# A change to a kernel

A Trainium2 kernel in Tile for eight cores. Each change is traced through the code before it is run; then its result is given, and at the end why.

## The inputs

From the reference program:

~~~python
kernel_name = 'mk_prb_d1_jaxref_r8_6be1d0'
_drawn_inputs = setup_float32
def setup_float32(seed: int=0):
    np.random.seed(seed)
    _w = jnp.asarray
    def _L0_attn_setup():
        import jax, jax.numpy as jnp
        import numpy as np
        import math
        HIDDEN = 128
        HEADS = 16
        HEAD_DIM = HIDDEN // HEADS
        B, S = (2, 256)
        def _xavier(key, shape):
            fan_in, fan_out = (shape[1], shape[0])
            limit = math.sqrt(6.0 / (fan_in + fan_out))
            return jax.random.uniform(key, shape, jnp.float32, -limit, limit)
        key = jax.random.key(0)
        ks = jax.random.split(key, 5)
        x = jax.random.normal(ks[0], (B, S, HIDDEN), jnp.float32)
        Wq = _xavier(ks[1], (HIDDEN, HIDDEN))
        Wk = _xavier(ks[2], (HIDDEN, HIDDEN))
        Wv = _xavier(ks[3], (HIDDEN, HIDDEN))
        Wo = _xavier(ks[4], (HIDDEN, HIDDEN))
        bq = jnp.zeros((HIDDEN,), jnp.float32)
        bk = jnp.zeros((HIDDEN,), jnp.float32)
        bv = jnp.zeros((HIDDEN,), jnp.float32)
        bo = jnp.zeros((HIDDEN,), jnp.float32)
        return {'x': x, 'Wq': Wq, 'bq': bq, 'Wk': Wk, 'bk': bk, 'Wv': Wv, 'bv': bv, 'Wo': Wo, 'bo': bo}
    _L0_attn_in = _L0_attn_setup()
    def _L0_ffn_setup():
        import jax, jax.numpy as jnp
        import numpy as np
        key = jax.random.key(0)
        k1, k2, k3 = jax.random.split(key, 3)
        B, T, D, E = (4, 256, 128, 8)
        x = jax.random.normal(k1, (B, T, D), dtype=jnp.float32)
        gate_w = jax.random.normal(k2, (E, D), dtype=jnp.float32) * (1.0 / np.sqrt(D))
        bound = float(np.sqrt(6.0 / (D + D)))
        We = jax.random.uniform(k3, (E, D, D), dtype=jnp.float32, minval=-bound, maxval=bound)
        return {'x': x, 'gate_w': gate_w, 'We': We}
    _L0_ffn_in = _L0_ffn_setup()
    _d = {'L0_attn_x': _L0_attn_in['x'], 'L0_attn_Wq': _L0_attn_in['Wq'], 'L0_attn_bq': _L0_attn_in['bq'], 'L0_attn_Wk': _L0_attn_in['Wk'], 'L0_attn_bk': _L0_attn_in['bk'], 'L0_attn_Wv': _L0_attn_in['Wv'], 'L0_attn_bv': _L0_attn_in['bv'], 'L0_attn_Wo': _L0_attn_in['Wo'], 'L0_attn_bo': _L0_attn_in['bo'], 'L0_ffn_gate_w': _L0_ffn_in['gate_w'], 'L0_ffn_We': _L0_ffn_in['We']}
    _x0 = _d['L0_attn_x']
    _d['L0_attn_x'] = jax.random.normal(jax.random.fold_in(jax.random.key(0), 1), (32, 256, 128), dtype=_x0.dtype)
    del _x0
    return _d
def setup_float32(seed=0):
    import zlib
    import numpy as np
    out = dict(_drawn_inputs(seed))
    spreads = {'L0_attn_bq': (0.0, 0.582),
     'L0_attn_bk': (0.0, 0.8),
     'L0_attn_bv': (0.0, 0.1),
     'L0_attn_bo': (0.0, 0.1)}
    factors = {}
    for name, (base, spread) in spreads.items():
        noise = np.random.default_rng([zlib.crc32(name.encode()), seed]).standard_normal(out[name].shape)
        drawn = base * np.exp(spread * noise) if base else spread * noise
        out[name] = jnp.asarray(drawn.astype(out[name].dtype))
    for name, factor in factors.items():
        out[name] = (out[name] * factor).astype(out[name].dtype)
    return out
def setup_inputs():
    return {k: jnp.asarray(v).astype(jnp.bfloat16) for k, v in setup_float32(0).items()}
~~~

## The kernel

This version passes the check below.

~~~python
import numpy as np
import ml_dtypes
from concourse import mybir
import concourse.bass as bass
from concourse.libnrt import (
    PhysicalAddress,
    get_dma_mask_from_physical,
    logical_to_physical_core_id,
)
BF = mybir.dt.bfloat16
F32 = mybir.dt.float32
AF = mybir.ActivationFunctionType
OP = mybir.AluOpType
AX = mybir.AxisListType
NEG = -1e30
def input_shard_spec():
    return {"L0_attn_x": (("core_a", "core_b", "hbm"), None, None)}
def bc(ap, axis, n):
    ap = ap.unsqueeze(axis)
    shape = list(ap.shape)
    shape[axis] = n
    return ap.to_broadcast(shape)
def constants():
    p = np.arange(128)
    ident = np.eye(128)
    r = p % 32
    col = np.arange(128)
    maskl = (r[:, None] == (col % 32)[None, :]).astype(np.float64)
    nat = 2 * (r % 16) + r // 16
    maskr = np.where(nat[:, None] > nat[None, 0:32], NEG, 0.0)
    kmask = ((p[:, None] % 32) // 8 == np.arange(128)[None, :] // 32).astype(np.float64)
    vmask = (p[:, None] // 32 == np.arange(4)[None, :]).astype(np.float64)
    selbo = np.zeros((128, 128))
    selbo[8, :] = 1.0
    ones = np.ones((128, 128))
    parts = dict(ident=ident, maskl=maskl, maskr=maskr, kmask=kmask,
                 vmask=vmask, selbo=selbo, ones=ones)
    off, o = {}, 0
    for k, v in parts.items():
        off[k] = (o, o + v.shape[1])
        o += v.shape[1]
    blob = np.concatenate(list(parts.values()), axis=1).astype(ml_dtypes.bfloat16)
    return blob, off
CHUNKS = [[0, 4], [1, 3], [2, 5, 6, 7]]
PIECES = {0: [(0, 128)], 1: [(32, 32), (64, 64)], 2: [(64, 64)], 3: [(96, 32)]}
def kernel(tc, ins, outs):
    nc = tc.nc
    x = ins["L0_attn_x"]
    out = outs[0]
    blob, off = constants()
    blob_d = nc.inline_tensor(blob.view(np.uint8), name="cblob").bitcast(BF)
    NB = blob.shape[1]
    scale = float(1.0 / np.sqrt(8.0))
    nc.scalar.preload_act_table_set("natural_log_exp_and_others")
    wscr = nc.dram_tensor("wscr", [64, 128], BF)
    with tc.sbuf_pool(name="sb", bufs=1) as sb, tc.sbuf_pool(name="eb", bufs=6) as eb, \
            tc.psum_pool(name="ps", bufs=1) as ps:
        def T(shape, dt, name):
            return sb.tile(shape, dt, name=name)
        xt = T([128, 4, 2, 128], BF, "xt")
        cb = T([128, NB], BF, "cb")
        rows = T([9, 128], BF, "rows")
        w4 = T([128, 4, 128], BF, "w4")
        we = T([128, 8, 128], BF, "we")
        C = {k: cb[:, a:b] for k, (a, b) in off.items()}
        bcol = T([128, 4], BF, "bcol")
        def xload(b0, b1):
            nc.sync.dma_start(out=xt[:, b0:b1].rearrange("p b t d -> p b (t d)"),
                              in_=x[b0:b1].rearrange("b (p t) d -> p b (t d)", t=2))
        def wload(i, n):
            nc.sync.dma_start(out=w4[:, i], in_=ins["L0_attn_" + n][:, :])
        def loads():
            for i, n in enumerate(["bq", "bk"]):
                nc.gpsimd.dma_start(out=bcol[:, i:i + 1], in_=ins["L0_attn_" + n][:].unsqueeze(1))
            xload(0, 1)
            nc.sync.dma_start(out=cb[:], in_=blob_d[:, :])
            wload(1, "Wk")
            wload(0, "Wq")
            xload(1, 4)
            wload(2, "Wv")
            nc.sync.dma_start(out=rows[0:8, :], in_=ins["L0_ffn_gate_w"][:, :])
            wload(3, "Wo")
            nc.sync.dma_start(out=we[:], in_=ins["L0_ffn_We"][:, :, :].rearrange("e d m -> d e m"))
            nc.gpsimd.dma_start(out=bcol[:, 2:3], in_=ins["L0_attn_bv"][:].unsqueeze(1))
            nc.gpsimd.dma_start(out=rows[8:9, :], in_=ins["L0_attn_bo"][:].unsqueeze(0))
        SA = ps.tile([128, 3, 512], F32, name="SA")
        SB = ps.tile([128, 2, 512], F32, name="SB")
        AVt = ps.tile([128, 512], F32, name="AV")
        AV = AVt[:, 0:288].rearrange("p (t s j e) -> p t s j e", t=2, s=4, j=4)
        MI = ps.tile([128, 512], F32, name="MI")
        FV = ps.tile([128, 512], F32, name="FV")
        MIb = MI[:].bitcast(BF).rearrange("p (a b) -> p a b", b=128)
        FVb = FV[:].bitcast(BF).rearrange("p (a b) -> p a b", b=128)
        SBb = SB[:].rearrange("p a b -> p (a b)").bitcast(BF).rearrange("p (a b) -> p a b", b=128)
        stats = T([128, 8, 6], F32, "stats")
        mv = T([128, 8, 2], F32, "mv")
        lnv = T([128, 8], F32, "lnv")
        rstd = T([128, 8], F32, "rstd")
        nm = T([128, 8], F32, "nm")
        epsc = T([128, 1], F32, "epsc")
        xn = T([128, 8, 128], BF, "xn")
        xT = T([128, 8, 128], BF, "xT")
        xnT = T([128, 4, 8, 2, 16], BF, "xnT")
        wT = T([128, 4, 128], BF, "wT")
        gT = T([128, 8], BF, "gT")
        gc = T([128, 8], F32, "gc")
        ghl = T([128, 16], BF, "ghl")
        bT = T([128, 4], F32, "bT")
        bqs = T([128, 1], F32, "bqs")
        bvb = T([128, 128], BF, "bvb")
        QT = T([128, 4, 256], BF, "QT")
        KT = T([128, 4, 8, 32], BF, "KT")
        Kz = T([128, 4, 8, 128], BF, "Kz")
        Vc = T([128, 4, 32, 9], BF, "Vc")
        Vx = T([128, 4, 32, 4, 9], BF, "Vx")
        vm = T([128, 4], F32, "vm")
        at = T([128, 4, 2, 128], BF, "at")
        attnT = T([128, 4, 256], BF, "attnT")
        rec = T([128, 4, 2, 16], F32, "rec")
        xc = T([128, 4, 256], F32, "xc")
        cbc = T([128, 128], F32, "cbc")
        wbt = T([128, 8, 8, 128], BF, "wbt")
        xs = T([128, 8, 8, 128], BF, "xs")
        yo = T([128, 4, 256], BF, "yo")
        recv = T([128, 8, 4, 256], BF, "recv")
        mm = nc.tensor.matmul
        def ln_bn(*bs):
            for b in bs:
                for t in range(2):
                    nc.vector.bn_stats(stats[:, 2 * b + t], xt[:, b, t])
        def ln_aggr(*bs):
            for b in bs:
                for t in range(2):
                    nc.vector.bn_aggr(mv[:, 2 * b + t], stats[:, 2 * b + t])
        def ln_rstd(b0, b1):
            s = slice(2 * b0, 2 * b1)
            nc.scalar.activation(lnv[:, s], mv[:, s, 1], AF.Ln, bias=epsc[:], scale=1.0)
            nc.scalar.activation(rstd[:, s], lnv[:, s], AF.Exp, scale=-0.5)
        def ln_xn(b):
            for i in (2 * b, 2 * b + 1):
                nc.vector.tensor_scalar(xn[:, i], xt[:, b, i % 2], mv[:, i, 0:1], rstd[:, i:i + 1],
                                        OP.subtract, OP.mult)
        def ln_xn_pool(b0, b1):
            sl = slice(2 * b0, 2 * b1)
            nc.gpsimd.tensor_scalar(nm[:, sl], mv[:, sl, 0], -1.0, 0.0, OP.mult, OP.add)
            for i in range(2 * b0, 2 * b1):
                nc.gpsimd.tensor_scalar(xn[:, i], xt[:, i // 2, i % 2], nm[:, i:i + 1], rstd[:, i:i + 1],
                                        OP.add, OP.mult)
        def x_t(b0, b1):
            for i in range(2 * (b1 - b0)):
                nc.tensor.transpose(FVb[:, i], xt[:, b0 + i // 2, i % 2], C["ident"])
        def x_ev(b0, b1):
            nc.scalar.activation(xT[:, 2 * b0:2 * b1], FVb[:, 0:2 * (b1 - b0)], AF.Copy)
        def xn_t(b):
            for t in range(2):
                nc.tensor.transpose(MIb[:, t], xn[:, 2 * b + t], C["ident"])
        def xn_ev(b):
            nc.vector.tensor_copy(xnT[:, b].rearrange("d k t p -> d t k p"),
                                  MIb[:, 0:2].rearrange("d t (k p) -> d t k p", p=16))
        def wtr(i, j):
            for k in range(i, j):
                nc.tensor.transpose(SBb[:, k], w4[:, k], C["ident"])
        def wev(i, j, eng=None):
            if eng is None:
                nc.scalar.activation(wT[:, i:j], SBb[:, i:j], AF.Copy)
            else:
                eng.tensor_copy(wT[:, i:j], SBb[:, i:j])
        def wo_t():
            nc.tensor.transpose(FVb[:, 0], w4[:, 3], C["ident"])
        def wo_ev():
            nc.vector.tensor_copy(wT[:, 3], FVb[:, 0])
        def bias():
            nc.vector.tensor_copy(bT[:, 0:2], bcol[:, 0:2])
            nc.vector.tensor_scalar(bqs[:], bT[:, 0:1], scale, None, OP.mult)
        def wgate_t():
            nc.tensor.transpose(FVb[:, 7, 0:8], rows[0:8, :], C["ident"][0:8, 0:8])
        def wgate_c():
            nc.vector.tensor_copy(gT[:], FVb[:, 7, 0:8])
        def wgate_m():
            mm(FV[:, 472:480], lhsT=C["ones"], rhs=gT[:], start=True, stop=True, skip_group_check=True)
        GD = [
            lambda: nc.vector.scalar_tensor_tensor(gc[:], FV[:, 472:480], -1.0 / 128.0, gT[:], OP.mult, OP.add),
            lambda: nc.vector.tensor_copy(ghl[:, 0:8], gc[:]),
            lambda: nc.vector.tensor_tensor(ghl[:, 8:16], gc[:], ghl[:, 0:8], OP.subtract),
        ]
        def qk_mm(b):
            r = xnT[:, b].rearrange("d k t p -> d (k t p)")
            mm(MI[:, 256:512], lhsT=wT[:, 1], rhs=r, start=True, stop=True)
            mm(MI[:, 0:256], lhsT=wT[:, 0], rhs=r, start=True, stop=True)
        def k_ev(b):
            nc.vector.tensor_scalar(KT[:, b].rearrange("d k p -> d (k p)"), MI[:, 256:512],
                                    bT[:, 1:2], None, OP.add)
        def q_ev(b):
            nc.scalar.activation(QT[:, b], MI[:, 0:256], AF.Identity, bias=bqs[:], scale=scale)
        def kz(b, ks, eng=None):
            o = Kz[:, b].rearrange("p k (j c) -> p k j c", j=4)
            km = C["kmask"].rearrange("p (j c) -> p j c", j=4)
            n = len(range(8)[ks])
            (eng or nc.vector).tensor_tensor(o[:, ks], bc(KT[:, b, ks], 2, 4), bc(km, 1, n), OP.mult)
        def v_ps(b):
            return AVt if b == 0 else MI
        def v_mm(b):
            P = v_ps(b)
            wv = wT[:, 2].rearrange("d (s j e) -> d j s e", s=4, j=4)
            for kb in range(8):
                l = xnT[:, b, kb].rearrange("d t p -> d (t p)")
                for j in range(4):
                    mm(P[32 * j:32 * j + 32, 32 * kb:32 * kb + 32], lhsT=l, rhs=wv[:, j],
                       start=(kb == 0), stop=(kb == 7), skip_group_check=True)
        def v_ev(b):
            nc.vector.tensor_copy(Vc[:, b, :, 0:8], v_ps(b)[:, 0:256].rearrange("p (a e) -> p a e", e=8))
        def v_x(b, nd):
            for j in range(4):
                eng = nc.vector if j < nd else nc.gpsimd
                eng.tensor_scalar(Vx[:, b, :, j], Vc[:, b], vm[:, j:j + 1], 1.0, OP.mult, OP.mult)
        def gates_mm():
            for i in range(8):
                for h in range(2):
                    mm(FV[:, 384 + 8 * i:392 + 8 * i], lhsT=xT[:, i], rhs=ghl[:, 8 * h:8 * h + 8],
                       start=(i == 0 and h == 0), stop=(h == 1), skip_group_check=True)
        z = FV[:, 384:448].rearrange("p (a e) -> p a e", e=8)
        top = T([128, 8, 8], F32, "top")
        dz = T([128, 8, 8], F32, "dz")
        sel = T([128, 8, 8], F32, "sel")
        ez = T([128, 8, 8], F32, "ez")
        sm = T([128, 8], F32, "sm")
        rs = T([128, 8], F32, "rs")
        wb = T([128, 8, 8], BF, "wb")
        wts = T([64, 128], BF, "wts")
        V = nc.vector
        def g_max():
            for i in range(8):
                V.max(top[:, i], z[:, i])
        G1 = [
            lambda: V.tensor_tensor(dz[:], z, bc(top[:, :, 0], 2, 8), OP.subtract),
            lambda: V.tensor_tensor(sel[:], z, bc(top[:, :, 1], 2, 8), OP.is_ge),
            lambda: V.tensor_tensor(dz[:], dz[:], bc(rstd[:], 2, 8), OP.mult),
        ]
        def g_exp():
            nc.scalar.activation(ez[:], dz[:], AF.Exp)
        G2 = [
            lambda: V.tensor_tensor(ez[:], ez[:], sel[:], OP.mult),
            lambda: V.tensor_reduce(sm[:], ez[:], AX.X, OP.add),
            lambda: V.reciprocal(rs[:], sm[:]),
            lambda: V.tensor_tensor(wb[:], ez[:], bc(rs[:], 2, 8), OP.mult),
        ]
        def wtrans():
            nc.tensor.transpose(FVb[0:64, 6], wb[:].rearrange("p a e -> p (a e)"), C["ident"])
        def wtrans_ev():
            V.tensor_copy(wts[:], FVb[0:64, 6])
            nc.sync.dma_start(out=wscr[:, :], in_=wts[:])
            for h in range(4):
                nc.sync.dma_start(
                    out=wbt[:, 2 * h:2 * h + 2].rearrange("p a e q -> p (a e q)"),
                    in_=wscr[16 * h:16 * h + 16, :].rearrange("a q -> (a q)").partition_broadcast(128))
        def xscale(i, eng=None):
            (eng or nc.vector).tensor_tensor(xs[:, i].rearrange("d e (k p) -> d e k p", p=16),
                                             bc(xnT[:, i // 2, :, i % 2], 1, 8),
                                             wbt[:, i].rearrange("d e (k p) -> d e k p", p=16), OP.mult)
        def resid():
            mm(FV[:, 256:384], lhsT=bvb[:], rhs=wT[:, 3], start=True, stop=False)
            mm(FV[:, 256:384], lhsT=C["selbo"][0:9, :], rhs=rows[:], start=False, stop=True)
        def bvb_():
            nc.vector.tensor_copy(bvb[:], bcol[:, 2:3].to_broadcast([128, 128]))
        def cbc_ev():
            nc.vector.tensor_copy(cbc[:], FV[:, 256:384])
        def resid_x(b):
            nc.gpsimd.tensor_tensor(xc[:, b].rearrange("p (t d) -> p t d", t=2), xt[:, b],
                                    bc(cbc[:], 1, 2), OP.add)
        def fill_mm(g, chunks):
            st = (SA, SB)[g % 2]
            m = len(chunks)
            os_ = [0] * m
            depth = max(len(CHUNKS[c]) for (_, c, _) in chunks)
            for n in range(depth):
                for i, (b, c, s) in enumerate(chunks):
                    if n >= len(CHUNKS[c]):
                        continue
                    kb = CHUNKS[c][n]
                    W = 256 - 32 * kb
                    R = slice(32 * s, 32 * s + 32)
                    mm(st[:, i, os_[i]:os_[i] + W], lhsT=Kz[R, b, kb], rhs=QT[R, b, 32 * kb:256],
                       start=(n == 0), stop=False, skip_group_check=True)
                for i, (b, c, s) in enumerate(chunks):
                    if n >= len(CHUNKS[c]):
                        continue
                    R = slice(32 * s, 32 * s + 32)
                    mm(st[:, i, os_[i]:os_[i] + 32], lhsT=C["maskl"][R, :], rhs=C["maskr"][R, :],
                       start=False, stop=True, skip_group_check=True)
                    os_[i] += 256 - 32 * CHUNKS[c][n]
            return None
        def fill_exp(g, chunks, es):
            st = (SA, SB)[g % 2]
            m = len(chunks)
            es[g] = eb.tile([128, 3, 384], BF, name="e")
            nc.scalar.activation(es[g][:, 0:m], st[:, 0:m, 0:384], AF.Exp)
        def av(chunk, ei):
            b, c, s = chunk
            o = 0
            for kb in CHUNKS[c]:
                for qb in range(kb, 8):
                    p0 = 32 * (qb % 4)
                    q = o + 32 * (qb - kb)
                    mm(AV[p0:p0 + 32, qb // 4, s], lhsT=ei[:, q:q + 32], rhs=Vx[:, b, 4 * kb + s],
                       start=(s == 0 and kb == 0 and qb < 4), stop=False, skip_group_check=True)
                o += 256 - 32 * kb
        def norm(b):
            a = AVt[:, 0:288].rearrange("p (t h e) -> p t h e", t=2, e=9)
            nc.vector.reciprocal(rec[:, b], a[:, :, :, 8])
            for t in range(2):
                nc.vector.tensor_tensor(at[:, b, t].rearrange("p (h e) -> p h e", e=8), a[:, t, :, 0:8],
                                        bc(rec[:, b, t], 2, 8), OP.mult)
        def attnt(b):
            for t in range(2):
                nc.tensor.transpose(MIb[:, t], at[:, b, t], C["ident"])
        def attn_ev(b):
            nc.vector.tensor_copy(attnT[:, b].rearrange("d (t k p) -> d k t p", t=2, p=16),
                                  MIb[:, 0:2].rearrange("d a (k t p) -> d (a k) t p", t=2, p=16))
        def ffn(b, ts=(0, 1)):
            for t in ts:
                i = 2 * b + t
                o = FV[:, 256 + 128 * t:384 + 128 * t]
                for e in range(8):
                    mm(o, lhsT=xs[:, i, e], rhs=we[:, e], start=(t == 0 and e == 0), stop=False,
                       skip_group_check=True)
        def wo(b):
            for t in range(2):
                o = FV[:, 256 + 128 * t:384 + 128 * t]
                mm(o, lhsT=attnT[:, b, 128 * t:128 * t + 128], rhs=wT[:, 3],
                   start=False, stop=True, skip_group_check=True)
        def yo_ev(b):
            nc.vector.tensor_tensor(yo[:, b], FV[:, 256:512], xc[:, b], OP.add)
        stream = [(b, c, s) for b in range(4) for c in range(3) for s in range(4)]
        fills, i = [], 0
        while i < 48:
            m = 3 if len(fills) % 2 == 0 else 2
            fills.append(stream[i:i + m])
            i += m
        es = {}
        hold = []
        left = [12] * 4
        def both(*fns):
            return list(fns)
        L = lambda f, *a: (lambda: f(*a))
        A8 = slice(0, 8)
        WARM = 6
        BG = {
            0: [L(v_mm, 0), L(xn_t, 1), L(wgate_m), L(ln_bn, 3), L(ln_aggr, 2, 3), L(v_ev, 0), GD[0], L(xn_ev, 1), GD[1],
                L(v_x, 0, 2), GD[2]],
            1: [L(ln_rstd, 2, 4), L(qk_mm, 1), L(gates_mm), L(k_ev, 1), L(g_max), L(kz, 1, A8)] + G1,
            2: [L(q_ev, 1), L(ln_xn_pool, 2, 4)],
            3: [L(g_exp), L(v_mm, 1), L(wo_t), G2[0], L(v_ev, 1), G2[1], L(wo_ev), G2[2], L(bvb_), G2[3], L(v_x, 1, 0)],
            4: [L(xn_t, 2), L(xn_ev, 2)],
            5: [L(wtrans), L(qk_mm, 2), L(wtrans_ev), L(k_ev, 2), L(kz, 2, A8), L(resid), L(cbc_ev), L(resid_x, 0)],
            6: [L(q_ev, 2), L(norm, 0)],
            7: [L(v_mm, 2), L(v_ev, 2), L(v_x, 2, 0), L(resid_x, 1)],
            8: [L(attnt, 0), L(attn_ev, 0)],
            9: [L(xn_t, 3), L(xn_ev, 3)],
            10: [L(qk_mm, 3), L(k_ev, 3), L(kz, 3, A8), L(xscale, 0), L(resid_x, 2)],
            11: [L(q_ev, 3), L(norm, 1), L(xscale, 1), L(xscale, 3, nc.gpsimd)],
            12: [L(v_mm, 3), L(ffn, 0, (0,)), L(v_ev, 3), L(v_x, 3, 2), L(xscale, 2)],
            13: [L(ffn, 0, (1,)), L(wo, 0), L(yo_ev, 0), L(attnt, 1), L(attn_ev, 1), L(xscale, 4)],
            14: [L(ffn, 1, (0,)), L(xscale, 5), L(resid_x, 3), L(xscale, 7, nc.gpsimd)],
            15: [L(ffn, 1, (1,)), L(wo, 1), L(yo_ev, 1), L(xscale, 6)],
            16: [L(norm, 2), L(ffn, 2, (0,))],
            17: [L(attnt, 2), L(attn_ev, 2), L(ffn, 2, (1,)), L(wo, 2), L(yo_ev, 2)],
            18: [L(ffn, 3, (0,)), L(ffn, 3, (1,))],
        }
        norm_at = {6: 0, 11: 1, 16: 2}
        def flush(normed):
            while hold:
                ch, ei = hold[0]
                if ch[0] > 0 and left[ch[0] - 1] == 0 and (ch[0] - 1) not in normed:
                    return
                hold.pop(0)
                av(ch, ei)
                left[ch[0]] -= 1
        with tc.manual_schedule():
            loads()
            nc.gpsimd.memset(epsc[:], 1e-5)
            nc.gpsimd.memset(Vc[:, :, :, 8:9], 1.0)
            nc.gpsimd.tensor_copy(vm[:], C["vmask"])
            outer = tc.collective(replica_groups=[list(range(8))], shared_outs=[recv[:]], sems=4)
            cc = outer.__enter__()
            dm = T([128, 512], BF, "dm")
            nc.vector.memset(dm[:], 0.5)
            for i in range(WARM):
                mm(AVt[:], lhsT=dm[:, 0:128], rhs=dm[:], start=True, stop=True)
            def warm(n):
                for _ in range(n):
                    mm(AVt[:, 288:512], lhsT=dm[:, 0:128], rhs=dm[:, 0:224], start=False, stop=True,
                       skip_group_check=True)
            ln_bn(0)
            ln_aggr(0)
            ln_rstd(0, 1)
            bias()
            x_t(0, 1)
            x_ev(0, 1)
            wtr(0, 2)
            wev(0, 2)
            ln_xn(0)
            xn_t(0)
            xn_ev(0)
            x_t(1, 4)
            x_ev(1, 4)
            qk_mm(0)
            warm(6)
            wgate_t()
            ln_bn(1)
            k_ev(0)
            q_ev(0)
            ln_aggr(1)
            kz(0, slice(0, 8, 4))
            ln_rstd(1, 2)
            wtr(2, 3)
            warm(3)
            fill_mm(0, fills[0])
            kz(0, slice(1, 4))
            wgate_c()
            kz(0, slice(5, 8), nc.gpsimd)
            ln_xn_pool(1, 2)
            wev(2, 3, nc.vector)
            ln_bn(2)
            for g, ch in enumerate(fills):
                fill_exp(g, ch, es)
                if g + 1 < len(fills):
                    fill_mm(g + 1, fills[g + 1])
                if g > 0:
                    hold.extend((c, es[g - 1][:, i]) for i, c in enumerate(fills[g - 1]))
                if g >= 2:
                    flush([b for gg, b in norm_at.items() if gg < g])
                for fn in BG.get(g, []):
                    fn()
                if g not in norm_at:
                    warm(4 if g < 2 else 2)
            hold.extend((c, es[len(fills) - 1][:, i]) for i, c in enumerate(fills[-1]))
            flush([0, 1, 2])
            norm(3)
            attnt(3)
            attn_ev(3)
            wo(3)
            yo_ev(3)
        if True:
            ov = out[:, :, :].rearrange("(r b) (p t) d -> p r b (t d)", b=4, t=2)
            for arm in tc.SwitchCoreId([mybir.EngineType.Pool, mybir.EngineType.SP], n=256):
                rank = arm.logical % 8
                me = logical_to_physical_core_id(arm.logical, arm.node_id_4)
                base = arm.logical - rank
                root = logical_to_physical_core_id(base, arm.node_id_4)
                pa = PhysicalAddress.from_phys(root, node_id=arm.node_id_4)
                if rank == 0:
                    masks = [get_dma_mask_from_physical(
                        logical_to_physical_core_id(base + r, arm.node_id_4), root) for r in range(1, 8)]
                    total = sum(bin(m).count("1") for m in masks)
                    cc.wait_entry_barrier(synchronizes=[recv[:]])
                    for b in range(4):
                        nc.sync.dma_start(out=ov[:, 0, b], in_=yo[:, b])
                        cc.wait_inc(cc.sems[b], total, acquire=[recv[:, 1:8, b]])
                        nc.sync.dma_start(out=ov[:, 1:8, b], in_=recv[:, 1:8, b])
                else:
                    mask = get_dma_mask_from_physical(me, root)
                    for b in range(4):
                        cc.remote_dma(recv[:, rank, b], yo[:, b], remote_sem=cc.sems[b], pid=pa.pnc,
                                      routing_id=pa.rid, dma_engine_mask=mask)
        outer.__exit__(None, None, None)
~~~

## The check

Each version is built for the chip and then run in the instruction-level simulator with its race detector on. The run must end, and the outputs must be finite and agree with the reference within bounds. A version can fail by a data race, a semaphore race, a deadlock, NaN or inf, wrong values, a read of memory that it has not written, or a refusal by the build. The simulator fills memory that was never written with NaN and refuses most reads of bytes that still belong to an earlier tile. Tile gives a tile its slot at its first write; tiles of one tag take their slots in the order in which the code first writes them, while other ready work may be reordered; a deadlock over slots is found when the kernel is built.

## Change 1, to the kernel above

~~~diff
--- before.py
+++ after.py
@@ -28,12 +28,15 @@
     maskl = (r[:, None] == (col % 32)[None, :]).astype(np.float64)
     nat = 2 * (r % 16) + r // 16
     maskr = np.where(nat[:, None] > nat[None, 0:32], NEG, 0.0)
+    maskp = np.zeros((128, 384))
+    for c in (0, 96, 160, 192, 288, 352):
+        maskp[:, c:c + 32] = maskr
     kmask = ((p[:, None] % 32) // 8 == np.arange(128)[None, :] // 32).astype(np.float64)
     vmask = (p[:, None] // 32 == np.arange(4)[None, :]).astype(np.float64)
     selbo = np.zeros((128, 128))
     selbo[8, :] = 1.0
     ones = np.ones((128, 128))
-    parts = dict(ident=ident, maskl=maskl, maskr=maskr, kmask=kmask,
+    parts = dict(ident=ident, maskl=maskl, maskr=maskr, maskp=maskp, kmask=kmask,
                  vmask=vmask, selbo=selbo, ones=ones)
     off, o = {}, 0
     for k, v in parts.items():
@@ -41,8 +44,12 @@
         o += v.shape[1]
     blob = np.concatenate(list(parts.values()), axis=1).astype(ml_dtypes.bfloat16)
     return blob, off
-CHUNKS = [[0, 4], [1, 3], [2, 5, 6, 7]]
-PIECES = {0: [(0, 128)], 1: [(32, 32), (64, 64)], 2: [(64, 64)], 3: [(96, 32)]}
+PARTS = [
+    [(0, 0, 0, 256), (256, 1, 128, 128)],
+    [(0, 2, 128, 128), (128, 3, 128, 128), (256, 4, 128, 128)],
+    [(0, 1, 32, 96), (96, 2, 64, 64), (160, 3, 96, 32), (192, 5, 160, 96), (288, 6, 192, 64), (352, 7, 224, 32)],
+]
+USES = [[(0, 0), (0, 1), (1, 1)], [(2, 1), (3, 1), (4, 1)], [(1, 0), (2, 0), (3, 0), (5, 1), (6, 1), (7, 1)]]
 def kernel(tc, ins, outs):
     nc = tc.nc
     x = ins["L0_attn_x"]
@@ -267,43 +274,59 @@
         def resid_x(b):
             nc.gpsimd.tensor_tensor(xc[:, b].rearrange("p (t d) -> p t d", t=2), xt[:, b],
                                     bc(cbc[:], 1, 2), OP.add)
+        ep = [sb.tile([128, 3, 2, 3, 128], BF, name=f"ep{i}") for i in range(3)]
         def fill_mm(g, chunks):
             st = (SA, SB)[g % 2]
-            m = len(chunks)
-            os_ = [0] * m
-            depth = max(len(CHUNKS[c]) for (_, c, _) in chunks)
+            depth = max(len(PARTS[c]) for (_, c, _) in chunks)
             for n in range(depth):
                 for i, (b, c, s) in enumerate(chunks):
-                    if n >= len(CHUNKS[c]):
+                    if n >= len(PARTS[c]):
                         continue
-                    kb = CHUNKS[c][n]
-                    W = 256 - 32 * kb
+                    o, kb, q, W = PARTS[c][n]
                     R = slice(32 * s, 32 * s + 32)
-                    mm(st[:, i, os_[i]:os_[i] + W], lhsT=Kz[R, b, kb], rhs=QT[R, b, 32 * kb:256],
+                    mm(st[:, i, o:o + W], lhsT=Kz[R, b, kb], rhs=QT[R, b, q:q + W],
                        start=(n == 0), stop=False, skip_group_check=True)
-                for i, (b, c, s) in enumerate(chunks):
-                    if n >= len(CHUNKS[c]):
-                        continue
-                    R = slice(32 * s, 32 * s + 32)
-                    mm(st[:, i, os_[i]:os_[i] + 32], lhsT=C["maskl"][R, :], rhs=C["maskr"][R, :],
-                       start=False, stop=True, skip_group_check=True)
-                    os_[i] += 256 - 32 * CHUNKS[c][n]
-            return None
+            for i, (b, c, s) in enumerate(chunks):
+                R = slice(32 * s, 32 * s + 32)
+                o, src = ((0, "maskr"), (256, "maskr"), (0, "maskp"))[c]
+                w = C[src].shape[1]
+                mm(st[:, i, o:o + w], lhsT=C["maskl"][R, :], rhs=C[src][R, :],
+                   start=False, stop=True, skip_group_check=True)
+        pcount = [0]
         def fill_exp(g, chunks, es):
             st = (SA, SB)[g % 2]
-            m = len(chunks)
-            es[g] = eb.tile([128, 3, 384], BF, name="e")
-            nc.scalar.activation(es[g][:, 0:m], st[:, 0:m, 0:384], AF.Exp)
-        def av(chunk, ei):
+            es[g] = []
+            nf = sum(1 for ch in chunks if ch[1] < 2)
+            i0 = 0
+            runs = []
+            for i, ch in enumerate(chunks):
+                kind = ch[1] == 2
+                if runs and runs[-1][0] == kind:
+                    runs[-1][2] = i + 1
+                else:
+                    runs.append([kind, i, i + 1])
+            for kind, a, z in runs:
+                if not kind:
+                    e = eb.tile([128, 3, 384], BF, name="e")
+                    nc.scalar.activation(e[:, 0:z - a], st[:, a:z, 0:384], AF.Exp)
+                    for i in range(a, z):
+                        es[g].append((chunks[i], [e[:, i - a, 128 * k:128 * k + 128] for k in range(3)]))
+                else:
+                    e = ep[pcount[0] % 3]
+                    pcount[0] += 1
+                    v = st[:, a:z, 0:384].rearrange("p c (t w) -> p c t w", t=2)
+                    o = 0
+                    for k in range(3):
+                        W = 96 - 32 * k
+                        nc.scalar.activation(e[:, 0:z - a, :, k, 128 - W:128], v[:, :, :, o:o + W], AF.Exp)
+                        o += W
+                    for i in range(a, z):
+                        es[g].append((chunks[i], [e[:, i - a, k // 3, k % 3] for k in range(6)]))
+        def av(chunk, ls):
             b, c, s = chunk
-            o = 0
-            for kb in CHUNKS[c]:
-                for qb in range(kb, 8):
-                    p0 = 32 * (qb % 4)
-                    q = o + 32 * (qb - kb)
-                    mm(AV[p0:p0 + 32, qb // 4, s], lhsT=ei[:, q:q + 32], rhs=Vx[:, b, 4 * kb + s],
-                       start=(s == 0 and kb == 0 and qb < 4), stop=False, skip_group_check=True)
-                o += 256 - 32 * kb
+            for (kb, t), l in zip(USES[c], ls):
+                mm(AV[:, t, s], lhsT=l, rhs=Vx[:, b, 4 * kb + s].rearrange("p j e -> p (j e)"),
+                   start=(s == 0 and kb == 0 and t == 0), stop=False, skip_group_check=True)
         def norm(b):
             a = AVt[:, 0:288].rearrange("p (t h e) -> p t h e", t=2, e=9)
             nc.vector.reciprocal(rec[:, b], a[:, :, :, 8])
@@ -348,23 +371,23 @@
             0: [L(v_mm, 0), L(xn_t, 1), L(wgate_m), L(ln_bn, 3), L(ln_aggr, 2, 3), L(v_ev, 0), GD[0], L(xn_ev, 1), GD[1],
                 L(v_x, 0, 2), GD[2]],
             1: [L(ln_rstd, 2, 4), L(qk_mm, 1), L(gates_mm), L(k_ev, 1), L(g_max), L(kz, 1, A8)] + G1,
-            2: [L(q_ev, 1), L(ln_xn_pool, 2, 4)],
-            3: [L(g_exp), L(v_mm, 1), L(wo_t), G2[0], L(v_ev, 1), G2[1], L(wo_ev), G2[2], L(bvb_), G2[3], L(v_x, 1, 0)],
+            2: [L(q_ev, 1), L(ln_xn_pool, 2, 4), L(wo_t)],
+            3: [L(g_exp), L(v_mm, 1), G2[0], L(v_ev, 1), G2[1], L(wo_ev), G2[2], L(bvb_), G2[3], L(v_x, 1, 0)],
             4: [L(xn_t, 2), L(xn_ev, 2)],
             5: [L(wtrans), L(qk_mm, 2), L(wtrans_ev), L(k_ev, 2), L(kz, 2, A8), L(resid), L(cbc_ev), L(resid_x, 0)],
             6: [L(q_ev, 2), L(norm, 0)],
             7: [L(v_mm, 2), L(v_ev, 2), L(v_x, 2, 0), L(resid_x, 1)],
             8: [L(attnt, 0), L(attn_ev, 0)],
-            9: [L(xn_t, 3), L(xn_ev, 3)],
-            10: [L(qk_mm, 3), L(k_ev, 3), L(kz, 3, A8), L(xscale, 0), L(resid_x, 2)],
-            11: [L(q_ev, 3), L(norm, 1), L(xscale, 1), L(xscale, 3, nc.gpsimd)],
-            12: [L(v_mm, 3), L(ffn, 0, (0,)), L(v_ev, 3), L(v_x, 3, 2), L(xscale, 2)],
-            13: [L(ffn, 0, (1,)), L(wo, 0), L(yo_ev, 0), L(attnt, 1), L(attn_ev, 1), L(xscale, 4)],
-            14: [L(ffn, 1, (0,)), L(xscale, 5), L(resid_x, 3), L(xscale, 7, nc.gpsimd)],
-            15: [L(ffn, 1, (1,)), L(wo, 1), L(yo_ev, 1), L(xscale, 6)],
-            16: [L(norm, 2), L(ffn, 2, (0,))],
-            17: [L(attnt, 2), L(attn_ev, 2), L(ffn, 2, (1,)), L(wo, 2), L(yo_ev, 2)],
-            18: [L(ffn, 3, (0,)), L(ffn, 3, (1,))],
+            9: [L(xn_t, 3), L(xn_ev, 3), L(xscale, 0)],
+            10: [L(qk_mm, 3), L(k_ev, 3), L(kz, 3, A8), L(xscale, 1), L(resid_x, 2)],
+            11: [L(q_ev, 3), L(norm, 1), L(ffn, 0, (0,)), L(xscale, 3, nc.gpsimd)],
+            12: [L(v_mm, 3), L(ffn, 0, (1,)), L(v_ev, 3), L(v_x, 3, 2), L(xscale, 2)],
+            13: [L(wo, 0), L(yo_ev, 0), L(attnt, 1), L(attn_ev, 1), L(xscale, 4)],
+            14: [L(ffn, 1, (0, 1)), L(xscale, 5), L(resid_x, 3), L(xscale, 7, nc.gpsimd)],
+            15: [L(wo, 1), L(yo_ev, 1), L(xscale, 6)],
+            16: [L(norm, 2), L(ffn, 2, (0, 1))],
+            17: [L(attnt, 2), L(attn_ev, 2)],
+            18: [L(wo, 2), L(yo_ev, 2), L(ffn, 3, (0, 1))],
         }
         norm_at = {6: 0, 11: 1, 16: 2}
         def flush(normed):
@@ -380,6 +403,8 @@
             nc.gpsimd.memset(epsc[:], 1e-5)
             nc.gpsimd.memset(Vc[:, :, :, 8:9], 1.0)
             nc.gpsimd.tensor_copy(vm[:], C["vmask"])
+            for t_ in ep:
+                nc.gpsimd.memset(t_[:], 0.0)
             outer = tc.collective(replica_groups=[list(range(8))], shared_outs=[recv[:]], sems=4)
             cc = outer.__enter__()
             dm = T([128, 512], BF, "dm")
@@ -410,12 +435,12 @@
             k_ev(0)
             q_ev(0)
             ln_aggr(1)
-            kz(0, slice(0, 8, 4))
+            kz(0, slice(0, 2))
             ln_rstd(1, 2)
             wtr(2, 3)
             warm(3)
             fill_mm(0, fills[0])
-            kz(0, slice(1, 4))
+            kz(0, slice(2, 5))
             wgate_c()
             kz(0, slice(5, 8), nc.gpsimd)
             ln_xn_pool(1, 2)
@@ -426,14 +451,14 @@
                 if g + 1 < len(fills):
                     fill_mm(g + 1, fills[g + 1])
                 if g > 0:
-                    hold.extend((c, es[g - 1][:, i]) for i, c in enumerate(fills[g - 1]))
-                if g >= 2:
+                    hold.extend(es[g - 1])
+                if g >= 3:
                     flush([b for gg, b in norm_at.items() if gg < g])
                 for fn in BG.get(g, []):
                     fn()
                 if g not in norm_at:
-                    warm(4 if g < 2 else 2)
-            hold.extend((c, es[len(fills) - 1][:, i]) for i, c in enumerate(fills[-1]))
+                    warm(2 if g < 2 else 0)
+            hold.extend(es[len(fills) - 1])
             flush([0, 1, 2])
             norm(3)
             attnt(3)
~~~

### Trace

1. Hunks in order.
 - `constants` gains `maskp` [128,384], so `cb` grows by 768 B per partition.
 - `CHUNKS` and `PIECES` give way to `PARTS` and `USES`.
 - Three `ep` tiles [128,3,2,3,128] are added in `sb`. `fill_mm`, `fill_exp` and `av` are rewritten, touching `SA`/`SB`, tag "e" and `AVt`.
 - `BG` moves `wo_t`, the `xscale` calls, `ffn` and `wo`, touching `FV`, `xs` and `yo`.
 - `ep` gets memsets. The early `kz` slices change. Flush starts at g >= 3, and there are fewer `warm` calls. `hold` takes `es[g-1]` directly.

2. Do `PARTS` cover the scores, with the mask in the right place? c=0: kb 0 with q 0..255 at columns 0..255, then kb 1 with q 128..255 at 256..383. The only diagonal block is at 0, and `maskr` goes to 0. c=1: kb 2, 3 and 4 over q 128..255. Only kb 4 has its diagonal here, at 256, where `(256, "maskr")` puts it. c=2: starts 0, 96, 160, 192, 288, 352 for kb 1, 2, 3, 5, 6, 7, each starting at its own q = 32·kb. `maskp` holds `maskr` at exactly those columns and zero elsewhere, which adds 0. Each chunk writes all of 0..383, so the Exp reads nothing unwritten.

3. PSUM bits in `SA`/`SB`. Each `i` is one 2 KiB bank. The n=0 matmul has `start=True` with 128 outputs, so it clears that bank's bits in every quadrant. Later parts have disjoint columns and overwrite; the mask follows and adds. One chunk keeps one `R`, so a single bank sees a single row tile within a fill. The next fill in the same bank comes after the Exp that reads it, which Tile orders. No clear lands mid-group.

4. `fill_exp` placement. `v` splits 384 into t=2, w=192. k=0,1,2 have W=96,64,32 and o=0,96,160. For t=0 these are kb 1, 2, 3; for t=1, columns 192, 288, 352 are kb 5, 6, 7. The output goes to `128 - W:128`, so kb 1 lands at 32..127, its local queries, and kb 7 at 96..127. The list `e[:, i - a, k // 3, k % 3]` gives (1,0),(2,0),(3,0),(5,1),(6,1),(7,1), the order of `USES[2]`. For full chunks the three 128-wide pieces match `USES[0]` and `USES[1]`. Half t=0 gets kb 0..3 and t=1 gets kb 0..7: complete causal coverage, no block twice.

5. What fills the low columns of `ep`? `nc.gpsimd.memset(t_[:], 0.0)` comes before any Exp in code order. Every later use writes the same column ranges, so the zeros survive and the earlier queries get zero. The memset is contiguous bf16 in SBUF, legal for GpSimd. The Exp patterns have three free dims (c, t, w) inside a partition, from PSUM to bf16 SBUF; the PSUM narrow-write rule does not concern them.

6. `ep` rotates by hand, so can an Exp be written in code before the `av` that reads the previous contents? Fills alternate 3 and 2 chunks, 19 in all. c=2 chunks are 8–11, 20–23, 32–35, 44–47.
 - Uses: g3→ep0, g4→ep1, g8→ep2, g9→ep0, g12→ep1, g13→ep2, g14→ep0, g17→ep1, g18→ep2.
 - Flush: g3 sends fills 0–2, g4 fill 3, g5 chunks 10 and 11 and stops at 12. g7 resumes with chunks 12–17. g8 sends fill 7, g9 fill 8, g10 chunk 23 and stops at 24. g12 resumes, g13 fill 12, g14 fill 13, g15 chunk 35 and stops at 36. g17 resumes, g18 fill 17, the tail fill 18.
 - ep0 is read at g4, rewritten g9, read g10, rewritten g14. ep1 is read at g5, rewritten g12, read g13, rewritten g17. ep2 is read at g9, rewritten g13, read g14, rewritten g18. Every read precedes the rewrite in code.

7. Tag "e", six slots. Full runs occur at g0,1,2,4,5,6,7,9,10,11,12,14,15,16,17, at most one per fill, since a run of four c=2 chunks cannot sit between two full ones. The tile at g7 replaces g0's (read at g3); g11 replaces g4's (chunk 12, read at g7); g16 replaces g9's (chunk 24, read at g12); g17 replaces g10's (read at g12). The release is always earlier on the PE queue, so no cycle forms.

8. `av` output. `lhsT` is [128,128], so M=128; the output partition is the local query, as `32 * (qb % 4)` gave before. `AV[:, t, s]` is [128,4,9] while the rhs is flattened to [128,36]. Does the builder take differing ranks? `v_mm` has a 2-D output with rhs `wv[:, j]`, 4 by 8, in the version that builds, so equal element counts suffice there. Sizes 36 and 36 agree.

9. AV bits. The first use per batch is chunk (b,0,0), `USES[0][0] = (0,0)`, s=0: start, four quadrants cleared in the whole bank. All other `AV` columns then overwrite first and add later. Batch b+1 starts only after `norm(b)` is in code, by the check in `flush`: chunk 12 at g7 after norm at g6, 24 at g12 after g11, 36 at g17 after g16. All chunks of a batch are flushed before its norm (g5, g10, g15). `warm` writes 288..511 only, which nobody reads. `v_ev(0)` in BG 0 precedes the first flush at g3.

10. Early `Kz`. Fill 0 is c=0, s=0..2: kb 0 and 1, written by `kz(0, slice(0, 2))`. Fill 1 holds (0,0,3) and (0,1,0): kb 0..4, with 2..4 written before the loop. Fill 3 is the first to need 5..7, which GpSimd writes before the loop.

11. `FV` moves. `wo_t` in BG 2 writes fp32 columns 0..63 after `gates_mm` and `G1` read 384..447. A bf16 transpose clears the bits as `first_mm` does, by the Trainium skill's PSUM page, but no group is open then. `wo_ev` follows in BG 3; columns 0..63 have no other writer between.

12. FFN order. xscale 0 (BG 9) and 1 (BG 10) precede `ffn(0)` at 11 and 12; the t=0 start clears the bank, and nothing else writes `FV` before `wo(0)` at 13. `ffn(1)` at 14 needs xs 2 (12) and 3 (11) and follows `yo_ev(0)`. `wo(1)` at 15 has attnT 1 from 13. `ffn(2)` at 16 needs xs 4 and 5 (13, 14). `wo(2)` and `yo_ev(2)` at 18 precede `ffn(3)`, whose xs 6 and 7 come from 15 and 14. `xc` 0..3 come from 5, 7, 10, 14. `attnt(2)` at 17 follows `norm(2)` at 16.

13. Names and space. `z` in `fill_exp` is local, so the outer `z` is unharmed. `nf` is unused. `flush` unpacks (chunk, list) pairs, which `es[g]` holds. Growth is 3·4608 + 768 B against large tiles totalling roughly 125 KiB, well below the limit.

14. Weighing. No fault is met. The riskiest new access is the hand-rotated `ep` overwrite, closed by `e = ep[pcount[0] % 3]` with the flush times of step 6. Remaining doubt lies in builder limits on the 5-D memset and the 4-D Exp patterns. A pass is forecast.

Verdict before the run: it passes the check (chance of passing: 87 in 100).

### Result

The version passed the check.

## Why change 1 passed

A near version read memory that it had not written, or went out of bounds:

~~~text
concourse.bass_interp.WorkerFailure: Worker process crashed during simulation: 1 (exit code 1), 2 (exit code 1), 3 (exit code 1), 4 (exit code 1), 5 (exit code 1), 6 (exit code 1), 7 (exit code 1), 8 (exit code 1)
Worker 1 raised RuntimeError: Attempt to read data for sbuf tensor Kz_133 (id: 30) accessed memory that's uninitialized
(The other workers' errors are in this exception's `raised`, and on stderr.)
~~~

From that version to this one:

~~~diff
--- before.py
+++ after.py
@@ -436,10 +436,10 @@
             q_ev(0)
             ln_aggr(1)
-            kz(0, slice(0, 8, 4))
+            kz(0, slice(0, 2))
             ln_rstd(1, 2)
             wtr(2, 3)
             warm(3)
             fill_mm(0, fills[0])
-            kz(0, slice(1, 4))
+            kz(0, slice(2, 5))
             wgate_c()
             kz(0, slice(5, 8), nc.gpsimd)
~~~

The place most easily broken is the first score fill's read of `Kz`. The old `CHUNKS` entry `[0, 4]` made chunk c=0 read key blocks 0 and 4. The new `PARTS[0]`, `[(0, 0, 0, 256), (256, 1, 128, 128)]`, makes it read blocks 0 and 1.

Fill 0 is three c=0 chunks, so `fill_mm(0, fills[0])` reads only `Kz` blocks 0 and 1. `kz(0, slice(0, 2))` writes both before it. `kz(0, slice(2, 5))` then supplies blocks 2 to 4 before the loop issues fill 1, which needs blocks 0 to 4. The GpSimd `kz(0, slice(5, 8), nc.gpsimd)` supplies 5 to 7, first read in fill 3.

The near version kept `kz(0, slice(0, 8, 4))`, which writes blocks 0 and 4. Block 1 came from `kz(0, slice(1, 4))`, placed after the fill. Its message names `Kz_133` and uninitialised memory; the only read of an unwritten block is the n=1 matmul of fill 0, `lhsT=Kz[R, b, kb]` with kb=1, which comes before that later `kz`.

The rule comes from the check's text and the message: NaN-filled memory that this core's own instructions fill must be written, in code order, before a matmul first reads it. Tile orders accesses it has seen, so a write issued after the read cannot supply it. In the original kernel the same stride-4 slice was right because `CHUNKS[0]` was `[0, 4]`.

The trace in hindsight. The forecast was right. Step 10 decided it: it ties fill 0 to blocks 0 and 1, fill 1 to 0 to 4, and fill 3 to 5 to 7, each written earlier. Step 14 instead named the `ep` rotation as the riskiest access; the near version failed on `Kz`.

No step that the verdict rests on is proved false. Step 13's `roughly 125 KiB` is too high for the tiles set against the growth: they come to about 110 KiB per partition, and to about 124 KiB only with the growth included; its conclusion stands. Step 11 is worded as if `gates_mm` read columns 384..447; it writes them, and `g_max` and `G1` read them. Recounted: 19 fills, the nine `ep` uses, the flush trips and the 15 "e" tiles all agree with the code.

Step 8 inferred from `v_mm` that a rank mismatch between output and rhs builds. Step 14 left open the 5-D memset and 4-D Exp patterns. The pass settles these for the build and simulator only; none was run on a chip.

To carry over. When a change regroups which blocks an early consumer reads, list the blocks of its first call and check that the partial producer issued before that call writes all of those.
